# A change to a kernel

A Trainium2 kernel in raw Bass. Each change is traced through the code before it is run; then its result is given, and at the end why.

## The inputs

The reference program's inputs, by name, type and shape:

~~~text
L0_attn_x: float32 [16, 256, 128]
L0_attn_w_qkv: float32 [384, 128]
L0_attn_b_qkv: float32 [384]
L0_attn_w_o: float32 [128, 128]
L0_attn_b_o: float32 [128]
L0_ffn_Wqkv: float32 [384, 128]
L0_ffn_bqkv: float32 [384]
L0_ffn_Wo: float32 [128, 128]
L0_ffn_bo: float32 [128]
L0_ffn_g1: float32 [128]
L0_ffn_be1: float32 [128]
L0_ffn_g2: float32 [128]
L0_ffn_be2: float32 [128]
L0_ffn_Wg: float32 [8, 128]
L0_ffn_W1: float32 [8, 128, 512]
L0_ffn_b1: float32 [8, 512]
L0_ffn_W2: float32 [8, 512, 128]
L0_ffn_b2: float32 [8, 128]
~~~

## The kernel

This version passes the check below. Parts that the changes do not touch are left out, as marked.

~~~python
from contextlib import ExitStack
import concourse.bass as bass
from concourse import mybir
F32 = mybir.dt.float32
BF16 = mybir.dt.bfloat16
I32 = mybir.dt.int32
ALU = mybir.AluOpType
ACT = mybir.ActivationFunctionType
AX = mybir.AxisListType
P = 128
B1, L1 = 16, 256
H1, C1 = 16, 8
SCALE1 = 1.0 / float(P) ** 0.5
EPS = 1e-5
NT = B1 * L1 // P
# ... lines 16 to 18 left out
LAST = B1 - 1
# ... lines 20 to 22 left out
def first_layer(nc, x, w_qkv, b_qkv, w_o, b_o, ident, identh, minus_half, xs, out, kept, loads2, loaded2):
    with ExitStack() as ctx:
        def sb(name, shape, dt=F32):
            return ctx.enter_context(nc.sbuf_tensor(name, shape, dt))
        def pb(name, shape, dt=F32):
            return ctx.enter_context(nc.psum_tensor(name, shape, dt))
        def sem(name):
            return ctx.enter_context(nc.semaphore(name))
# ... lines 31 to 40 left out
        x_all = sb("x_all", [P, NT, P])
# ... lines 42 to 59 left out
        on = sb("on", [P, 2, P])
# ... lines 61 to 71 left out
        S = {n: sem(n) for n in names}
# ... lines 73 to 78 left out
        turns = {}
# ... lines 80 to 95 left out
        def keys(b, h, rows, cols):
            tile, at, i = place(h)
# ... lines 98 to 103 left out
        def queries(b, h, rows, cols):
            tile, at, _ = place(h)
# ... lines 106 to 108 left out
        def _(pe):
            T = nc.tensor
            def begin(*name):
                bank, before = turns[name]
                pe.wait_ge(S[f"free{bank}"], before)
                return bank
            bank = begin("w")
            pe.wait_ge(S["consts"], 2)
# ... lines 117 to 166 left out
            def scores(b, h):
# ... lines 168 to 171 left out
                elif h < 5:
                    pe.wait_ge(S["a_free"], 16 * B1)
# ... lines 174 to 259 left out
            pe.wait_ge(S["w_ok"], 5)
# ... lines 261 to 279 left out
        def _(dve):
# ... lines 281 to 292 left out
            def keys_in(b):
                bank, before = turns[("k", b)]
                dve.wait_ge(S[f"full{bank}"], before + 1)
# ... lines 296 to 300 left out
                dve.wait_ge(S[f"free{bank}"], before + 1)
                dve.sem_inc(S["k_ok"])
            def residual(b):
                bank, before = turns[("out", b)]
                dve.wait_ge(S[f"full{bank}"], before + 1)
                dve.wait_ge(S["xnb_ok"], b + 1)
                dve.wait_ge(S["x1_ok"], b)
                V.tensor_tensor(out=r1[:, :, :], in0=misc[bank][:, 0:2 * P].rearrange("p (c d) -> p c d", c=2),
                                in1=xnb_all[:, 2 * b:2 * b + 2, :], op=ALU.add).then_inc(S[f"free{bank}"], 1)
            def residual_stats(b):
                bank, before = turns[("out", b)]
                dve.wait_ge(S[f"free{bank}"], before + 1)
                ln_stats(1, b, r1, mv_r)
            def maxima(b, n):
                h = n ^ 2
                dve.wait_ge(S["a_full"], 16 * b + n + 1)
                if n % 8 == 0 and b >= 2:
                    bank, before = turns[("max", b - 2, n // 8)]
                    dve.wait_ge(S[f"full{bank}"], before + 1)
                V.tensor_reduce(nmax[:, b % 2, :, h], psA[:, n % 2, :].rearrange("p (c m) -> p c m", c=2),
                                AX.X, ALU.max, negate=True).then_inc(S["a_free"], 1)
            def normalise(b, hf):
# ... lines 323 to 325 left out
                bank, before = turns[("tokens", b, hf)]
                dve.wait_ge(S[f"full{bank}"], before + 1)
# ... lines 328 to 330 left out
                V.tensor_tensor(out=on[:, :, hf * 64:(hf + 1) * 64].rearrange("p c (k e) -> p c k e", e=C1),
                                in0=o[:, :, :, 0:C1],
                                in1=rden[:, :, :].unsqueeze(3).broadcast_to([P, 2, 8, C1]),
                                op=ALU.mult).then_inc(S[f"free{bank}"], 1)
# ... lines 335 to 355 left out
            for k in range(2):
                V.tensor_copy(wqk[:, k, 0, :].rearrange("p (g r) -> p g r", r=32)[:, :, 0:24]
                              .rearrange("p g (i c) -> p i g c", c=C1),
                              misc[0][:, k * P:k * P + 96].rearrange("p (i g c) -> p i g c", g=4, c=C1)
                              ).then_inc(S["w_ok"], 1)
                V.tensor_copy(wqk[:, k, 1, :].rearrange("p (g r) -> p g r", r=32)[:, :, 0:C1],
                              misc[0][:, k * P + 96:(k + 1) * P].rearrange("p (g c) -> p g c", c=C1)
                              ).then_inc(S["w_ok"], 1)
            V.tensor_copy(wvo[:, :, :].rearrange("p a d -> p (a d)"), misc[0][:, 2 * P:4 * P]).then_inc(S["w_ok"], 1)
            dve.wait_ge(S["w_ok"], 5)
# ... lines 366 to 369 left out
            dve.wait_ge(S["consts"], 2)
            V.tensor_reduce(same32[:, :], ident[:, :].rearrange("p (g r) -> p r g", r=32), AX.X,
                            ALU.add).then_inc(S["m_step"], 1)
            dve.wait_ge(S["m_step"], 1)
            V.tensor_reduce(rows_of[:, :], same32[:, 0:24].rearrange("p (i c) -> p i c", c=C1), AX.X,
                            ALU.add).then_inc(S["m_step"], 1)
            dve.wait_ge(S["m_step"], 2)
            V.tensor_tensor(rows_of[:, :], rows_of[:, :], same32[:, 24:27], ALU.add).then_inc(S["m_step"], 1)
# ... lines 378 to 390 left out
        def _(act):
            A = nc.scalar
            def ready(*name):
                bank, before = turns[name]
                act.wait_ge(S[f"full{bank}"], before + 1)
                return bank
            def turned_x(b):
# ... lines 398 to 401 left out
                A.activation(xnT[:, b % 2, :], misc[bank][:, 0:L1], ACT.Copy).then_inc(S[f"free{bank}"], 1)
# ... lines 403 to 411 left out
            def values_in(b):
                bank = ready("v", b)
                act.wait_ge(S["av_done"], count(4 * (b - SLOTS + 1)))
                A.activation(v32[:, b % SLOTS, :, :, 0:C1],
                             misc[bank][:, 0:2 * P].rearrange("p (a h c) -> p a h c", a=2, c=C1),
                             ACT.Copy).then_inc(S[f"free{bank}"], 1)
                _, before = turns[("v", b)]
                act.wait_ge(S[f"free{bank}"], before + 1)
                act.sem_inc(S["v_ok"])
            def max_rows(b, hf):
                act.wait_ge(S[f"mrow{hf}"], 32 * b)
                bank = ready("max", b, hf)
                A.activation(mT[:, hf, :], misc[bank][0:HALF, 0:L1], ACT.Copy).then_inc(S[f"free{bank}"], 1)
            def out_rows(b, hf):
# ... lines 426 to 428 left out
                A.activation(osb[:, hf, :], psO[:, :], ACT.Copy).then_inc(S["o_ev"], 1)
# ... lines 430 to 435 left out
            def iteration(i):
                here, next_, done = fits(i, 0), fits(i, 1), fits(i, -1)
                for g in range(8):
# ... lines 439 to 455 left out
                    if g == 7 and done:
# ... lines 457 to 459 left out
                        A.activation(onT[:, :], misc[bank][:, 0:L1], ACT.Identity, bias=bv_col[:, :]
# ... lines 461 to 466 left out
                queries_in(b)
                if b == 0:
                    act.wait_ge(S["v_zero"], 2)
                values_in(b)
            act.wait_ge(S["ld_v"], 32)
            max_rows(0, 0)
            for i in range(LAST + 3):
                iteration(i)
        @block.gpsimd
        def _(pool):
            G = nc.gpsimd
            G.memset(ident[:, :], 0.0).then_inc(S["consts"], 1)
            G.memset(brow[:, :, :, :], 0.0).then_inc(S["brow0"], 1)
            pool.wait_ge(S["consts"], 1)
            G.affine_select(out=ident[:, :], in_=ident[:, :], compare_op=ALU.not_equal, fill=1.0, base=0,
                            pattern=[[-1, P]], channel_multiplier=1).then_inc(S["consts"], 1)
# ... lines 483 to 487 left out
            G.memset(minus_half[:, :], -0.5).then_inc(S["consts"], 1)
            G.memset(wqk[:, :, :, :], 0.0).then_inc(S["w_zero"], 1)
            pool.wait_ge(S["consts"], 3)
            def ln_scale(kind, b, mv):
                step = f"ln{kind}_step"
                pool.wait_ge(S[f"aggr{kind}"], b + 1)
                G.tensor_scalar(ve[kind][:, :], mv[:, :, 1], EPS, None, ALU.add).then_inc(S[step], 1)
                G.tensor_scalar(nm[kind][:, :], mv[:, :, 0], -1.0, None, ALU.mult).then_inc(S[step], 1)
# ... lines 496 to 498 left out
            def norm_x(b):
                pool.wait_ge(S["xn_ok"], b)
                ln_scale(0, b, mv_x[:, 2 * b:2 * b + 2, :])
                if b >= 2:
                    bank, before = turns[("xT", b - 2)]
                    pool.wait_ge(S[f"full{bank}"], before + 1)
# ... lines 505 to 508 left out
            def add_bo(b):
                pool.wait_ge(S["xn_ok"], b + 1)
                G.tensor_tensor(xnb_all[:, 2 * b:2 * b + 2, :], xn[:, b % 2, :, :],
                                bo_row[:, :].unsqueeze(1).broadcast_to([P, 2, P]), ALU.add).then_inc(S["xnb_ok"], 1)
            def spread(b):
                pool.wait_ge(S["k_ok"], b + 1)
                pool.wait_ge(S["b_full"], count(16 * (b - SLOTS + 1)))
                G.tensor_tensor(km[:, b % SLOTS, :, :],
                                kraw[:, b % SLOTS, 0, :].unsqueeze(1).broadcast_to([P, 3, L1]),
                                rows_of[:, :].unsqueeze(2).broadcast_to([P, 3, L1]), ALU.mult).then_inc(S["km_ok"], 1)
            def add_attention(b):
# ... lines 520 to 525 left out
                G.tensor_tensor(x_all[:, 2 * b:2 * b + 2, :], nr[:, :, :], x_all[:, 2 * b:2 * b + 2, :],
                                ALU.add).then_inc(S["x1_ok"], 1)
# ... lines 528 to 551 left out
        def _(sp):
# ... lines 553 to 556 left out
            def max_rows(b, hf):
                bank, before = turns[("max", b, hf)]
                sp.wait_ge(S[f"free{bank}"], before + 1)
# ... lines 560 to 563 left out
            def x1_over(b):
                sp.wait_ge(S["x1_ok"], b + 1)
                sp.dma_start(xs[(L1 // 32) * b:(L1 // 32) * (b + 1), :, :].rearrange("p j d -> p (j d)"),
                             x_all[:, 2 * b:2 * b + 2, :].rearrange("p c d -> p (c d)")).then_inc(S["stored"], 16)
            def x1_out(b):
                sp.dma_start(out[b * L1:(b + 1) * L1, :].rearrange("(p c) d -> p c d", p=P),
                             x_all[:, 2 * b:2 * b + 2, :]).then_inc(kept, 16)
            def iteration(i):
                if fits(i, 0):
                    max_rows(i, 1)
                if fits(i, -3):
                    x1_over(i - 3)
                    x1_out(i - 3)
# ... lines 577 to 580 left out
            sp.wait_ge(S["brow0"], 1)
            for k in range(2):
                whole = b_qkv[k * P:(k + 1) * P].rearrange("(o i g c) -> o i g c", o=1, g=4, c=C1)
                to = brow[:, k, :, :].rearrange("p t (g r) -> p t g r", r=32)
                for i in range(3):
                    sp.dma_start(to[:, 0, :, i * C1:(i + 1) * C1], whole[:, i, :, :]).then_inc(S["ld_b"], 16)
                sp.dma_start(to[:, 1, :, 0:C1], whole[:, 3, :, :]).then_inc(S["ld_b"], 16)
            load_x(2)
            sp.dma_start(bv_col[:, :], b_qkv[2 * P:3 * P].rearrange("(p o) -> p o", o=1),
                         allow_slow_non_contiguous=True).then_inc(S["ld_v"], 16)
            sp.dma_start(bo_row[:, :], b_o.partition_broadcast(P)).then_inc(S["ld_v"], 16)
            load_x(3)
            for to, source in loads2:
                sp.dma_start(to, source, allow_slow_non_contiguous=True).then_inc(loaded2, 16)
            max_rows(0, 0)
            for i in range(LAST + 3):
                iteration(i)
# ... lines 598 to 604 stand in the diff
NSTEP = NT // 2
NE, DF = 8, 512
NS = (B1 * L1 + NE * (P - 1)) // P
REGION = NT * P + P
LAST_ROW = NE * REGION + (NS - NT) * P
YROW = P + 16
NPAD = NE + NS - NT
CHUNK = 8
# ... lines 613 to 626 left out
def second_attention(nc, parameters, loaded2, loads2, ident, identh, minus_half, xs, y_all, logits, w, loaded, loads,
                     y_sorted, slots, slot_i, base, sorting, sent, zeros, pad_i, padded):
    u_nat, wg_nat, u_col, rows = parameters
    with ExitStack() as ctx:
        def sb(name, shape, dt=F32):
            return ctx.enter_context(nc.sbuf_tensor(name, shape, dt))
        def pb(name):
            return ctx.enter_context(nc.psum_tensor(name, [P, 512], F32))
        uT = sb("uT", [P, 4, P])
        wgT = sb("wgT", [P, NE])
        before = sb("before", [P, P])
        every = sb("every", [P, P])
        pref = sb("pref", [P, NE])
# ... lines 640 to 643 left out
        run = [sb(f"run{k}", [P, CHUNK // 2 + CHUNK, NE]) for k in range(2)]
# ... lines 645 to 650 left out
        ends = [sb(f"ends{k}", [P, NE // 2 + NE]) for k in range(2)]
# ... lines 652 to 657 left out
        same = sb("same", [P, 8])
        mask = sb("mask", [P, P], BF16)
# ... lines 660 to 666 left out
        qT2 = sb("qT2", [P, 2, H2, L1])
# ... lines 668 to 683 left out
        psS = [pb("psS0"), pb("psS1")]
        psP = [pb("psP0"), pb("psP1")]
        names = ["passed", "wT_full", "wT_ok", "same_ok", "zeros_ok", "consts", "sorting", "mine_ok",
                 "sums_full", "sums_read", "base_ok", "slots_ok", "pads_ok", "tail", "start_ok", "owner_ok", "rows_ok", "back_ok",
                 "q_zero", "mask_ok", "xst", "xagg", "xstep", "xrs_ok", "xn2_ok", "xnb2_ok", "xy_full", "xy_read",
                 "qk_full", "q_ok", "k_ok", "vo_full", "v2_ok", "r2_ok", "s_full", "m_step", "max_ok", "p_ok",
                 "rd_ok", "pn_ok", "pt_full", "pt_ok", "al_full", "att_ok", "lg_ok", "yst", "yagg", "ystep",
                 "yln_step", "y_ok", "y_kept", "ids_ok", "biases", "b1_full", "b2_full"]
        S = {n: ctx.enter_context(nc.semaphore("l2_" + n)) for n in names}
        def has(t, lag):
            return not isinstance(t, int) or 0 <= t - lag < NSTEP
        def pipeline(iteration):
            def run():
                for t in range(NSTEP + 8):
                    iteration(t, t % 4)
            return run
# ... lines 700 to 702 left out
        @block.tensor
        def _(pe):
            T = nc.tensor
            pe.wait_ge(loaded2, 16 * len(loads2))
            for k in range(4):
                last = T.transpose(psS[0][:, k * P:(k + 1) * P], u_nat[:, k, :], ident[:, :])
# ... lines 709 to 715 stand in the diff
                pe.wait_ge(S["mine_ok"], k + 1)
                pe.wait_ge(S["sums_read"], k)
                flat = mine[:, 0:CHUNKS[k][1], :].rearrange("p j e -> p (j e)")
                T.matmul(psAL[:, SUMS:SUMS + n], before[:, :], flat, start=True, stop=True)
                T.matmul(psAL[:, SUMS + n:SUMS + 2 * n], every[:, :], flat, start=True,
                         stop=True).then_inc(S["sums_full"], 1)
            def iteration(t, m):
                if has(t, 1):
# ... lines 724 to 726 left out
                    for k in range(2):
                        last = T.matmul(psQK[:, k * L1:(k + 1) * L1], uT[:, k, :], xy[:, (m - 1) % 2, 0:L1],
                                        start=True, stop=True)
                    last.then_inc(S["qk_full"], 1)
                if has(t, 1) or has(t, 5):
                    pe.wait_ge(S["v2_ok"], count(min(t - 1, NSTEP) if isinstance(t, int) else t - 1))
                    pe.wait_ge(S["r2_ok"], count(t - 5))
                    if has(t, 1):
                        for c in range(2):
                            last = T.matmul(psVO[:, c * P:(c + 1) * P], xy[:, (m - 1) % 2, c * P:(c + 1) * P],
                                            uT[:, 2, :], start=True, stop=True)
                    if has(t, 5):
                        pe.wait_ge(S["att_ok"], count(t - 4))
                        for c in range(2):
                            last = T.matmul(psVO[:, (2 + c) * P:(3 + c) * P], attT[:, c * P:(c + 1) * P],
                                            uT[:, 3, :], start=True, stop=True)
# ... lines 743 to 748 stand in the diff
                        pe.wait_ge(S["p_ok"], count(8 * (i - 1) + 4 * c + 4))
                        for h in range(H2):
                            at = psS[c][:, h * P:(h + 1) * P]
                            T.matmul(at, identh[:, :], mask[:, :], start=True, stop=False)
                            last = T.matmul(at, qT2[:, n, h, c * P:(c + 1) * P],
                                            kT2[:, n, c * P:(c + 1) * P], start=False, stop=True)
                        last.then_inc(S["s_full"], 1)
                if has(t, 0) or has(t, 7):
                    pe.wait_ge(S["xy_read"], count(t))
                    if has(t, 0):
                        pe.wait_ge(S["xn2_ok"], count(t + 1))
                        for c in range(2):
                            last = T.transpose(psXY[:, c * P:(c + 1) * P], x2n[:, m % 2, c, :], ident[:, :])
                    if has(t, 7):
                        pe.wait_ge(S["y_ok"], count(t - 6))
                        for c in range(2):
                            last = T.transpose(psXY[:, (2 + c) * P:(3 + c) * P], yout[:, (m - 7) % 2, c, :],
                                               ident[:, :])
                    last.then_inc(S["xy_full"], 1)
                if has(t, 4) or has(t, 8):
                    pe.wait_ge(S["att_ok"], count(min(t - 4, NSTEP) if isinstance(t, int) else t - 4))
                    pe.wait_ge(S["lg_ok"], count(t - 8))
                    pe.wait_ge(S["sums_read"], sum(at < t for at in SORT_AT))
# ... lines 772 to 789 left out
                if has(t, 3):
                    i = t - 3
                    for c in range(2):
                        pe.wait_ge(S["pn_ok"], count(2 * i + c + 1))
                        pe.wait_ge(S["pt_ok"], count(2 * (i - 1) + c + 1))
                        for h in range(H2):
                            last = T.transpose(psP[c][:, h * P:(h + 1) * P], prob[:, (m - 3) % 2, c, h, :],
                                               ident[:, :])
# ... lines 798 to 801 left out
            T.transpose(psS[0][:, 0:NE * DF // P], w["b1n"][:, :], ident[0:NE * DF // P, 0:NE * DF // P]
# ... lines 803 to 806 left out
            for e in range(NE):
                to = psS[e // 4][0:1, (e % 4) * P:(e % 4 + 1) * P]
                for f in range(DF // P):
                    last = T.matmul(to, w["b1T"][:, e * 4 + f:e * 4 + f + 1], w["w2"][:, f, e * P:(e + 1) * P],
                                    start=(f == 0), stop=(f == DF // P - 1))
            last.then_inc(S["b2_full"], 1)
# ... lines 813 to 828 stand in the diff
                    V.bn_stats(st_x[:, c, :], xs_flat[:, bass.ds(i * L1 + c * P, P)]).then_inc(S["xst"], 1)
                for c in range(2):
                    dve.wait_ge(S["xst"], count(2 * i + c + 1))
                    dve.sem_inc(S["passed"])
                    last = V.bn_aggr(mv_x[:, c, :], st_x[:, c, :])
                last.then_inc(S["xagg"], 1)
            def apply_x(i, n):
# ... lines 836 to 838 left out
                for c in range(2):
                    last = V.tensor_scalar(x2n[:, n, c, :], xs_flat[:, bass.ds(i * L1 + c * P, P)],
                                           nm_x[:, c:c + 1], rs_x[:, c:c + 1], ALU.add, ALU.mult)
                last.then_inc(S["xn2_ok"], 1)
            def maxima(i, c):
                dve.wait_ge(S["s_full"], count(2 * i + c + 1))
                V.tensor_reduce(nmax2[:, c, :], psS[c][:, :].rearrange("p (h k) -> p h k", h=H2), AX.X,
# ... lines 846 to 848 left out
                V.tensor_scalar(nbias[:, c, :], nmax2[:, c, :], SCALE2, None,
                                ALU.mult).then_inc(S["max_ok"], 1)
            Z = CHUNK // 2
# ... lines 852 to 856 left out
            def mark(k):
# ... lines 858 to 860 left out
                dve.wait_ge(S["consts"], 2)
# ... lines 862 to 870 left out
            def find(k):
# ... lines 872 to 876 left out
                for step in range(steps):
                    a, b = run[step % 2], run[1 - step % 2]
                    sort_step(V.tensor_tensor(b[:, Z:Z + n, :], a[:, Z:Z + n, :],
                                              a[:, Z - 2 ** step:Z + n - 2 ** step, :], ALU.add))
                upto = run[steps % 2]
                V.tensor_tensor(place[:, 0:n, :], psAL[:, SUMS:SUMS + n * NE].rearrange("p (j e) -> p j e", e=NE),
                                upto[:, Z - 1:Z - 1 + n, :], ALU.add).then_inc(S["sums_read"], 1)
                dve.wait_ge(S["sums_read"], k + 1)
                sort_step(V.tensor_tensor(place[:, 0:n, :], place[:, 0:n, :],
                                          base[:, :].unsqueeze(1).broadcast_to([P, n, NE]), ALU.add))
                V.tensor_tensor(base[:, :], base[:, :], upto[:, Z + n - 1, :], ALU.add).then_inc(S["base_ok"], 1)
                sort_step(V.tensor_tensor(place[:, 0:n, :], place[:, 0:n, :], mine[:, 0:n, :], ALU.mult))
                dve.wait_ge(S["base_ok"], k + 1)
                sort_step(V.tensor_reduce(slots[:, first:first + n], place[:, 0:n, :], AX.X, ALU.add))
                V.tensor_copy(slot_i[:, first:first + n], slots[:, first:first + n]).then_inc(S["slots_ok"], 1)
            def finish_y(i, n, t):
                dve.wait_ge(S["yln_step"], 3 * i + 2)
                V.tensor_tensor(yg[:, :, :], yn[:, :, :], rows[:, 1:2, :].broadcast_to([P, 2, P]),
                                ALU.mult).then_inc(S["yln_step"], 1)
                dve.wait_ge(S["yln_step"], 3 * i + 3)
                dve.wait_ge(S["xy_full"], t)
                dve.wait_ge(S["y_kept"], count(i - 1))
                V.tensor_tensor(yout[:, n, :, :], yg[:, :, :], rows[:, 2:3, :].broadcast_to([P, 2, P]),
                                ALU.add).then_inc(S["y_ok"], 1)
            def iteration(t, m):
                if t in SORT_AT:
# ... lines 903 to 908 stand in the diff
                    V.tensor_scalar(kT2[:, (m - 1) % 2, :], psQK[:, L1:2 * L1], u_col[:, 1:2], None,
                                    ALU.add).then_inc(S["k_ok"], 1)
                if has(t, 0):
                    apply_x(t, m % 2)
                if has(t, 3):
                    i, n = t - 3, (m - 3) % 2
                    for c in range(2):
# ... lines 916 to 919 left out
                        V.tensor_tensor(out=prob[:, n, c, :, :], in0=prob[:, n, c, :, :],
                                        in1=rden2[:, c, :].unsqueeze(2).broadcast_to([P, H2, P]),
                                        op=ALU.mult).then_inc(S["pn_ok"], 1)
# ... lines 923 to 926 left out
                if has(t, 7):
# ... lines 928 to 930 left out
                    V.tensor_copy(y_all[:, bass.ds(i * 2, 2), 0:P], yout[:, n, :, :]).then_inc(S["y_kept"], 1)
                if late(t) and has(t, 6):
                    finish_y(t - 6, m % 2, t)
                if has(t, 5):
# ... lines 935 to 940 left out
                    V.tensor_tensor(out=r2[:, n, :, :], in0=psVO[:, L1:2 * L1].rearrange("p (c d) -> p c d", c=2),
                                    in1=y_all[:, bass.ds(i * 2, 2), 0:P], op=ALU.add).then_inc(S["r2_ok"], 1)
# ... lines 943 to 962 left out
            V.tensor_copy(pad_i[:, :], base[:, :]).then_inc(S["pads_ok"], 1)
# ... lines 964 to 977 left out
            V.tensor_scalar(hop[:, :], ends[0][:, Y:], -float(P), float(REGION), ALU.mult, ALU.add)
            for k in range(3):
                a, b = ends[k % 2], ends[1 - k % 2]
                step(V.tensor_tensor(b[:, Y:], a[:, Y:], a[:, Y - 2 ** k:Y + NE - 2 ** k], ALU.add))
            end = ends[1]
            step(V.tensor_tensor(past[:, :, :], end[:, Y:].unsqueeze(1).broadcast_to([P, NS, NE]),
                                 number[:, 0:NS].unsqueeze(2).broadcast_to([P, NS, NE]), ALU.is_le))
            step(V.tensor_tensor(hops[:, :, :], past[:, :, :], hop[:, :].unsqueeze(1).broadcast_to([P, NS, NE]),
                                 ALU.mult))
            step(V.tensor_reduce(row[:, :], hops[:, :, :], AX.X, ALU.add))
            step(V.scalar_tensor_tensor(out=row[:, :], in0=number[:, 0:NS], scalar=float(P), in1=row[:, :],
                                        op0=ALU.mult, op1=ALU.add))
            V.tensor_copy(row_i[:, :], row[:, :]).then_inc(S["rows_ok"], 1)
            step(V.tensor_reduce(owner[:, :], past[:, :, :], AX.X, ALU.add))
            step(V.tensor_scalar(owner[:, :], owner[:, :], float(NE - 1), None, ALU.min))
            V.tensor_scalar(w1_i[:, :], owner[:, :], float(DF), None, ALU.mult).then_inc(S["owner_ok"], 1)
            V.tensor_scalar(w2_i[:, :], owner[:, :], float(P), None, ALU.mult).then_inc(S["owner_ok"], 1)
            V.tensor_scalar(b1_i[:, :], owner[:, :], float(DF // P), None, ALU.mult).then_inc(S["owner_ok"], 1)
            dve.wait_ge(S["b2_full"], 1)
            dve.wait_ge(S["ids_ok"], 3)
            for k in range(2):
                V.tensor_tensor(w["b2p"][0:1, k * 512:(k + 1) * 512], psS[k][0:1, :],
                                w["b2r"][0:1, k * 512:(k + 1) * 512], ALU.add).then_inc(S["biases"], 1)
        @block.scalar
# ... lines 1002 to 1008 stand in the diff
                for h in range(H2):
                    A.activation(prob[:, n, c, h, :], psS[c][:, h * P:(h + 1) * P], ACT.Exp,
                                 bias=nbias[:, c, h:h + 1], scale=SCALE2,
# ... lines 1012 to 1017 stand in the diff
                    for h in range(H2):
                        mine = slice(C2 * h, C2 * h + C2)
                        last = A.activation(qT2[mine, (m - 1) % 2, h, :], psQK[mine, 0:L1], ACT.Identity,
                                            bias=u_col[mine, 0:1])
                    last.then_inc(S["q_ok"], 1)
                if has(t, 4):
                    i = t - 4
                    for c in range(2):
                        act.wait_ge(S["pt_full"], count(2 * i + c + 1))
                        act.wait_ge(S["al_full"], count(i))
                        A.activation(probT[:, c, :], psP[c][:, :], ACT.Copy).then_inc(S["pt_ok"], 1)
                if has(t, 0) or has(t, 7):
                    act.wait_ge(S["xy_full"], count(t + 1))
                    act.wait_ge(S["vo_full"], count(min(t - 1, NSTEP) if isinstance(t, int) else t - 1))
                    act.wait_ge(S["al_full"], count(t - 4))
                    lo, hi = (0 if has(t, 0) else L1), (2 * L1 if has(t, 7) else L1)
                    A.activation(xy[:, m % 2, lo:hi], psXY[:, lo:hi], ACT.Copy).then_inc(S["xy_read"], 1)
                if has(t, 1):
                    act.wait_ge(S["vo_full"], count(t))
                    act.wait_ge(S["al_full"], count(t - 4))
                    A.activation(v2[:, (m - 1) % 4, :, :].rearrange("p c d -> p (c d)"), psVO[:, 0:L1],
                                 ACT.Copy).then_inc(S["v2_ok"], 1)
                if has(t, 2):
                    exponentials(t - 2, m % 2, 0)
                if has(t, 4):
                    act.wait_ge(S["al_full"], count(t - 3))
                    act.wait_ge(S["vo_full"], count(t))
                    A.activation(attT[:, :], psAL[:, 0:L1], ACT.Identity, bias=u_col[:, 2:3]
# ... lines 1046 to 1050 left out
            A.activation(w["b1T"][:, :], psS[0][:, 0:NE * DF // P], ACT.Copy).then_inc(S["biases"], 1)
            A.activation(w["nb1T"][:, :], psS[0][:, 0:NE * DF // P], ACT.Copy, scale=-1.0).then_inc(S["biases"], 1)
            act.wait_ge(S["zeros_ok"], 1)
            act.wait_ge(S["pads_ok"], 1)
            for e in range(0, NE, 2):
                r = act.value_load(pad_i[0:1, e:e + 1], min_val=0, max_val=LAST_ROW - P)
                act.dma_start(y_sorted[bass.ds(r, P), :], zeros[:, e, :]).then_inc(padded, 16)
# ... lines 1058 to 1086 stand in the diff
                G.tensor_scalar(ve[:, :], mv[:, :, 1], EPS, None, ALU.add).then_inc(S[step], 1)
                G.tensor_scalar(nm[:, :], mv[:, :, 0], -1.0, None, ALU.mult).then_inc(S[step], 1)
                pool.wait_ge(S[step], count(2 * i + 2))
                return G.tensor_tensor(rs[:, :], ve[:, :], minus_half[:, :], ALU.pow)
            def ready_x(i, n):
                scale_of("xagg", "xstep", i, mv_x, ve_x, nm_x, rs_x).then_inc(S["xrs_ok"], 1)
            def add_bo(i, n):
                pool.wait_ge(S["xn2_ok"], count(i + 1))
                G.tensor_tensor(y_all[:, bass.ds(i * 2, 2), 0:P], x2n[:, n, :, :],
                                rows[:, 0:1, :].broadcast_to([P, 2, P]), ALU.add).then_inc(S["xnb2_ok"], 1)
            def send(k, first, n):
# ... lines 1098 to 1100 left out
                for j in range(lo + first, lo + first + n):
                    G.indirect_dma_start(y_sorted, bass.IndirectOffsetOnAxis(slot_i[:, j:j + 1], 0), y_all[:, j, :],
                                         None).then_inc(sent, 16)
            def finish_y(i, n, t):
                pool.wait_ge(S["yln_step"], 3 * i + 2)
                G.tensor_tensor(yg[:, :, :], yn[:, :, :], rows[:, 1:2, :].broadcast_to([P, 2, P]),
                                ALU.mult).then_inc(S["yln_step"], 1)
                pool.wait_ge(S["yln_step"], 3 * i + 3)
                pool.wait_ge(S["xy_full"], t)
                pool.wait_ge(S["y_kept"], count(i - 1))
                G.tensor_tensor(yout[:, n, :, :], yg[:, :, :], rows[:, 2:3, :].broadcast_to([P, 2, P]),
                                ALU.add).then_inc(S["y_ok"], 1)
# ... lines 1113 to 1120 stand in the diff
                    for e in range(NE):
                        last = G.memset(start[:, e:e + 1], float(e * REGION))
                    last.then_inc(S["start_ok"], 1)
                if has(t, 6):
                    i, n = t - 6, m % 2
                    if late(t):
# ... lines 1127 to 1130 left out
                    for c in range(2):
                        last = G.tensor_scalar(yn[:, c, :], r2[:, n, c, :], nm_y[:, c:c + 1], rs_y[:, c:c + 1],
                                               ALU.add, ALU.mult)
# ... lines 1134 to 1141 left out
        def _(sp):
            for to, source in loads:
                sp.dma_start(to, source, allow_slow_non_contiguous=True).then_inc(loaded, 16)
            sp.wait_ge(S["zeros_ok"], 1)
            sp.dma_start(y_sorted[NE * REGION:LAST_ROW, :].rearrange("(p n) d -> p (n d)", p=P),
                         zeros[:, NE:, :].rearrange("p n d -> p (n d)")).then_inc(padded, 16)
            sp.wait_ge(S["pads_ok"], 1)
            for e in range(1, NE, 2):
                r = sp.value_load(pad_i[0:1, e:e + 1], min_val=0, max_val=LAST_ROW - P)
                sp.dma_start(y_sorted[bass.ds(r, P), :], zeros[:, e, :]).then_inc(padded, 16)
NF = DF // P
RING = 24
WRING = 8
SIZES = [4] * 8 + [3, 2, 2]
FIRST = [sum(SIZES[:g]) for g in range(len(SIZES))]
GROUPS = len(SIZES)
# ... lines 1158 to 1169 left out
def experts(nc, w, ident, kept, sorting, sent, padded, y_sorted, out):
    with ExitStack() as ctx:
        def sb(name, shape, dt=F32):
            return ctx.enter_context(nc.sbuf_tensor(name, shape, dt))
        def pb(name):
            return [ctx.enter_context(nc.psum_tensor(f"{name}{k}", [P, 512], F32)) for k in range(2)]
# ... lines 1176 to 1180 left out
        z0 = sb("z0", [P, 2, 4, P])
        z1 = sb("z1", [P, 2, 4, P])
        z2 = sb("z2", [P, 2, 4, P])
        wz = sb("wz", [P, WRING, P])
# ... lines 1185 to 1191 left out
        names = ["consts", "t_full", "yT_ok", "own_ok", "h_full", "h_ok", "o_full", "z0_ok", "st0", "st1", "mv0",
                 "mv1", "sd0", "sd1", "inv0", "inv1", "rs0", "rs1", "z1_ok", "z2_step", "z2_ok", "w_ok"]
        names += [f"ys{r}" for r in range(RING)] + [f"put{r}" for r in range(WRING)]
        S = {n: ctx.enter_context(nc.semaphore("ex_" + n)) for n in names}
        w1_i, w2_i, b1_i, row_i = sorting
        def ends(g):
            return FIRST[g] + SIZES[g]
        def group(t):
            return next(g for g in range(GROUPS) if t < ends(g))
        def at(t, lag):
            for g in range(GROUPS):
# ... lines 1203 to 1212 stand in the diff
            T = nc.tensor
            def turn(t):
                pe.wait_ge(S[f"ys{t % RING}"], 16 * (t // RING + 1))
                if t >= 2:
                    pe.wait_ge(S["yT_ok"], t - 1)
                T.transpose(psT[t % 2][:, 0:P], ys[:, t % RING, 0:P], ident[:, :]).then_inc(S["t_full"], 1)
# ... lines 1219 to 1227 left out
            def output(t):
                g = group(t)
                k = t - FIRST[g]
# ... lines 1231 to 1235 left out
                T.matmul(to, w["top"][:, :], w["b2p"][:, bass.ds(e, P)], start=True, stop=False)
# ... lines 1237 to 1250 left out
        def _(dve):
# ... lines 1252 to 1260 left out
            def summed(g):
                n = SIZES[g]
                dve.wait_ge(S["o_full"], ends(g))
                if g >= 2:
                    dve.wait_ge(S["z1_ok"], ends(g - 2))
                V.tensor_tensor(z0[:, g % 2, 0:n, :], psO[g % 2][:, 0:n * P].rearrange("p (k d) -> p k d", d=P),
                                ys[:, FIRST[g] % RING:FIRST[g] % RING + n, 0:P], ALU.add).then_inc(S["z0_ok"], 1)
            def statistics(kind, g, ks, src):
                if ks[0] == 0:
                    dve.wait_ge(S["z0_ok" if kind == 0 else "z2_ok"], g + 1)
                    dve.wait_ge(S[f"mv{kind}"], g)
                for k in ks:
                    V.bn_stats(st[kind][:, k, :], src[:, k, :]).then_inc(S[f"st{kind}"], 1)
            def moments(kind, g):
                dve.wait_ge(S[f"st{kind}"], ends(g))
# ... lines 1276 to 1279 left out
            def scales(kind, g):
                n, s = SIZES[g], g % 2
                dve.wait_ge(S[f"sd{kind}"], g + 1)
                if g >= 2:
                    dve.wait_ge(S["w_ok" if kind else "z1_ok"], ends(g - 2))
                V.reciprocal(rs[kind][:, s, 0:n], sd[kind][:, 0:n]).then_inc(S[f"inv{kind}"], 1)
                dve.wait_ge(S[f"inv{kind}"], g + 1)
                V.scalar_tensor_tensor(out=nb[kind][:, s, 0:n], in0=mv[kind][:, 0:n, 0], scalar=-1.0,
                                       in1=rs[kind][:, s, 0:n], op0=ALU.mult, op1=ALU.mult
                                       ).then_inc(S[f"rs{kind}"], 1)
            def affine(g):
                n = SIZES[g]
                dve.wait_ge(S["z1_ok"], ends(g))
                if g >= 2:
                    dve.wait_ge(S["w_ok"], ends(g - 2))
                V.tensor_tensor(z2[:, g % 2, 0:n, :], z1[:, g % 2, 0:n, :],
                                w["g2r"][:, :].unsqueeze(1).broadcast_to([P, n, P]), ALU.mult
                                ).then_inc(S["z2_step"], 1)
                dve.wait_ge(S["z2_step"], g + 1)
                V.tensor_tensor(z2[:, g % 2, 0:n, :], z2[:, g % 2, 0:n, :],
                                w["be2r"][:, :].unsqueeze(1).broadcast_to([P, n, P]), ALU.add
                                ).then_inc(S["z2_ok"], 1)
            for t in range(STEPS):
                if t < NS:
# ... lines 1304 to 1310 stand in the diff
                    statistics(0, g, range(0, min(2, SIZES[g])), z0[:, g % 2, :, :])
                if (g := at(t, 3)) is not None:
# ... lines 1313 to 1322 stand in the diff
            A = nc.scalar
            def fetch(t):
                e = act.value_load(w1_i[0:1, t:t + 1], min_val=0, max_val=(NE - 1) * DF)
                if t >= 3:
                    act.wait_ge(S["h_full"], t - 2)
                A.activation(own[:, t % 3, :], w["w1"][:, bass.ds(e, DF)], ACT.Copy).then_inc(S["own_ok"], 1)
            def turned(t):
# ... lines 1330 to 1332 left out
                A.activation(yT[:, t % 3, :], psT[t % 2][:, 0:P], ACT.Copy).then_inc(S["yT_ok"], 1)
            def deviation(kind, g):
                n = SIZES[g]
                act.wait_ge(S["consts"], 1)
                act.wait_ge(S[f"mv{kind}"], g + 1)
                act.wait_ge(S[f"inv{kind}"], g)
                A.activation(sd[kind][:, 0:n], mv[kind][:, 0:n, 1], ACT.Sqrt, bias=eps[:, :]
                             ).then_inc(S[f"sd{kind}"], 1)
# ... lines 1341 to 1346 stand in the diff
            turned(1)
            for t in range(STEPS):
# ... lines 1349 to 1368 stand in the diff
            G = nc.gpsimd
            G.memset(eps[:, :], EPS).then_inc(S["consts"], 1)
            def put(t):
                pool.wait_ge(S["w_ok"], t + 1)
                G.indirect_dma_start(out, bass.IndirectOffsetOnAxis(ids[:, t % RING, P:P + 1], 0),
# ... lines 1374 to 1382 stand in the diff
            sp.wait_ge(padded, 16 * (NE + 1))
            for t in range(NS):
                r = sp.value_load(row_i[0:1, t:t + 1], min_val=0, max_val=LAST_ROW - P)
                if t >= RING:
                    before = t - RING
                    sp.wait_ge(S[f"put{before % WRING}"], 16 * (before // WRING + 1))
                sp.dma_start(ys[:, t % RING, :], y_sorted[bass.ds(r, P), :]).then_inc(S[f"ys{t % RING}"], 16)
            for r in range(WRING):
                sp.wait_ge(S[f"put{r}"], 16 * len(range(r, NS, WRING)))
def build_program(nc, a, out):
    with ExitStack() as ctx:
        ident = ctx.enter_context(nc.sbuf_tensor("ident", [P, P], F32))
        identh = ctx.enter_context(nc.sbuf_tensor("identh", [P, P], BF16))
        minus_half = ctx.enter_context(nc.sbuf_tensor("minus_half", [P, 2], F32))
        xs = ctx.enter_context(nc.sbuf_tensor("xs", [P, NT, P], F32))
        y_sorted = nc.dram_tensor("y_sorted", (LAST_ROW, YROW), F32).ap()
        kept = ctx.enter_context(nc.semaphore("kept"))
# ... lines 1400 to 1402 left out
        first_layer(nc, a["x"], a["w_qkv"], a["b_qkv"], a["w_o"], a["b_o"], ident, identh, minus_half, xs, out,
                    kept, loads2, loaded2)
        y_all = ctx.enter_context(nc.sbuf_tensor("y_all", [P, NT, YROW], F32))
# ... lines 1406 to 1408 left out
        base = ctx.enter_context(nc.sbuf_tensor("base", [P, NE], F32))
# ... lines 1410 to 1413 left out
        zeros = ctx.enter_context(nc.sbuf_tensor("zeros", [P, NPAD, YROW], F32))
# ... lines 1415 to 1441 left out
~~~

## The check

Each version is built for the chip and then run in the instruction-level simulator with its race detector on. The run must end, and the outputs must be finite and agree with the reference within bounds. A version can fail by a data race, a semaphore race, a deadlock, NaN or inf, wrong values, a read of memory that it has not written, or a refusal by the build. The simulator fills memory that was never written with NaN and refuses most reads of bytes that still belong to an earlier tile.

## Change 1, to the kernel above

~~~diff
--- before.py
+++ after.py
@@ -598,7 +598,6 @@
             x1_over(LAST)
             x1_out(LAST)
             sp.wait_ge(S["stored"], 16 * B1)
-            sp.wait_ge(kept, 16 * B1)
 H2, C2 = 4, 32
 S2 = B1
 SCALE2 = 1.0 / float(C2) ** 0.5
@@ -709,7 +708,6 @@
             last = T.transpose(psS[1][:, 0:NE], wg_nat[:, :], ident[0:NE, 0:NE])
             last.then_inc(S["wT_full"], 1)
             pe.wait_ge(S["wT_ok"], 2)
-            pe.wait_ge(S["mask_ok"], 1)
             def sums(k):
                 n = CHUNKS[k][1] * NE
                 pe.wait_ge(S["consts"], 2)
@@ -743,6 +741,7 @@
                     last.then_inc(S["vo_full"], 1)
                 if has(t, 2):
                     i, n = t - 2, (m - 2) % 2
+                    pe.wait_ge(S["mask_ok"], 1)
                     pe.wait_ge(S["q_ok"], count(i + 1))
                     pe.wait_ge(S["k_ok"], count(i + 1))
                     for c in range(2):
@@ -813,16 +812,14 @@
         @block.vector
         def _(dve):
             V = nc.vector
-            V.tensor_reduce(same[:, :], ident[:, :].rearrange("p (s r) -> p r s", r=8), AX.X,
-                            ALU.add).then_inc(S["same_ok"], 1)
-            dve.wait_ge(S["same_ok"], 1)
-            V.tensor_scalar(mask[:, :].rearrange("p (s r) -> p s r", r=8),
-                            same[:, :].unsqueeze(1).broadcast_to([P, S2, 8]), -1.0, 1e30, ALU.add,
-                            ALU.mult).then_inc(S["mask_ok"], 1)
-            dve.wait_ge(S["wT_full"], 1)
-            V.tensor_copy(uT[:, :, :].rearrange("p k d -> p (k d)"), psS[0][:, :]).then_inc(S["wT_ok"], 1)
-            V.tensor_copy(wgT[:, :], psS[1][:, 0:NE]).then_inc(S["wT_ok"], 1)
             dve.wait_ge(loaded2, 16 * len(loads2))
+            def make_mask():
+                V.tensor_reduce(same[:, :], ident[:, :].rearrange("p (s r) -> p r s", r=8), AX.X,
+                                ALU.add).then_inc(S["same_ok"], 1)
+                dve.wait_ge(S["same_ok"], 1)
+                V.tensor_scalar(mask[:, :].rearrange("p (s r) -> p s r", r=8),
+                                same[:, :].unsqueeze(1).broadcast_to([P, S2, 8]), -1.0, 1e30, ALU.add,
+                                ALU.mult).then_inc(S["mask_ok"], 1)
             def norm_x(i, n):
                 dve.wait_ge(S["xn2_ok"], count(i))
                 for c in range(2):
@@ -903,6 +900,8 @@
                     mark(SORT_AT[t])
                 if has(t, 0):
                     norm_x(t, m % 2)
+                if isinstance(t, int) and t == 0:
+                    make_mask()
                 if has(t, 1):
                     dve.wait_ge(S["qk_full"], count(t))
                     dve.wait_ge(S["s_full"], count(2 * (t - 1) - 2))
@@ -1002,7 +1001,9 @@
         def _(act):
             A = nc.scalar
             act.wait_ge(loaded2, 16 * len(loads2))
-            act.wait_ge(S["q_zero"], 1)
+            act.wait_ge(S["wT_full"], 1)
+            A.activation(uT[:, :, :].rearrange("p k d -> p (k d)"), psS[0][:, :], ACT.Copy).then_inc(S["wT_ok"], 1)
+            A.activation(wgT[:, :], psS[1][:, 0:NE], ACT.Copy).then_inc(S["wT_ok"], 1)
             def exponentials(i, n, c):
                 act.wait_ge(S["max_ok"], count(2 * i + c + 1))
                 act.wait_ge(S["pt_full"], count(2 * (i - 2) + c + 1))
@@ -1012,6 +1013,7 @@
                                  accum_out=den[:, n, c, h:h + 1]).then_inc(S["p_ok"], 1)
             def iteration(t, m):
                 if has(t, 1):
+                    act.wait_ge(S["q_zero"], 1)
                     act.wait_ge(S["qk_full"], count(t))
                     act.wait_ge(S["s_full"], count(2 * (t - 1) - 2))
                     act.wait_ge(S["k_ok"], count(t))
@@ -1058,29 +1060,31 @@
         @block.gpsimd
         def _(pool):
             G = nc.gpsimd
-            G.memset(zeros[:, :, :], 0.0).then_inc(S["ids_ok"], 1)
-            pool.wait_ge(S["ids_ok"], 1)
-            G.iota(zeros[:, :, P:P + 1].bitcast(I32), [[1, NPAD]], base=B1 * L1, channel_multiplier=NPAD
-                   ).then_inc(S["zeros_ok"], 1)
-            G.memset(y_all[:, :, P:], 0.0)
-            G.memset(w["b2p"][:, :], 0.0)
-            G.memset(w["top"][:, :], 0.0).then_inc(S["ids_ok"], 1)
-            pool.wait_ge(S["ids_ok"], 2)
-            G.memset(w["top"][0:1, :], 1.0).then_inc(S["ids_ok"], 1)
-            G.iota(y_all[:, :, P:P + 1].bitcast(I32), [[1, NT]], base=0, channel_multiplier=NT
-                   ).then_inc(S["ids_ok"], 1)
-            pool.wait_ge(S["ids_ok"], 4)
-            for e in range(NE):
-                G.memset(pref[:, e:e + 1], float(NE - e))
-                G.memset(base[:, e:e + 1], float(e * REGION))
-            for k in range(2):
-                G.memset(run[k][:, 0:CHUNK // 2, :], 0.0)
-            G.memset(every[:, :], 1.0).then_inc(S["consts"], 1)
-            pool.wait_ge(S["consts"], 1)
-            G.affine_select(out=before[:, :], in_=every[:, :], compare_op=ALU.is_gt, fill=0.0, base=0,
-                            pattern=[[1, P]], channel_multiplier=-1).then_inc(S["consts"], 1)
-            G.memset(qT2[:, :, :, :], 0.0).then_inc(S["q_zero"], 1)
             pool.wait_ge(loaded2, 16 * len(loads2))
+            def blank_rows():
+                G.memset(zeros[:, :, :], 0.0).then_inc(S["ids_ok"], 1)
+                pool.wait_ge(S["ids_ok"], 1)
+                G.iota(zeros[:, :, P:P + 1].bitcast(I32), [[1, NPAD]], base=B1 * L1, channel_multiplier=NPAD
+                       ).then_inc(S["zeros_ok"], 1)
+            def token_numbers():
+                G.memset(y_all[:, :, P:], 0.0)
+                G.memset(w["b2p"][:, :], 0.0)
+                G.memset(w["top"][:, :], 0.0).then_inc(S["ids_ok"], 1)
+                pool.wait_ge(S["ids_ok"], 2)
+                G.memset(w["top"][0:1, :], 1.0).then_inc(S["ids_ok"], 1)
+                G.iota(y_all[:, :, P:P + 1].bitcast(I32), [[1, NT]], base=0, channel_multiplier=NT
+                       ).then_inc(S["ids_ok"], 1)
+                pool.wait_ge(S["ids_ok"], 4)
+            def sort_constants():
+                for e in range(NE):
+                    G.memset(pref[:, e:e + 1], float(NE - e))
+                    G.memset(base[:, e:e + 1], float(e * REGION))
+                for k in range(2):
+                    G.memset(run[k][:, 0:CHUNK // 2, :], 0.0)
+                G.memset(every[:, :], 1.0).then_inc(S["consts"], 1)
+                pool.wait_ge(S["consts"], 1)
+                G.affine_select(out=before[:, :], in_=every[:, :], compare_op=ALU.is_gt, fill=0.0, base=0,
+                                pattern=[[1, P]], channel_multiplier=-1).then_inc(S["consts"], 1)
             def scale_of(agg, step, i, mv, ve, nm, rs):
                 pool.wait_ge(S[agg], count(i + 1))
                 pool.sem_inc(S["passed"])
@@ -1113,8 +1117,12 @@
             def iteration(t, m):
                 if has(t, 0):
                     ready_x(t, m % 2)
+                if isinstance(t, int) and t == 0:
+                    G.memset(qT2[:, :, :, :], 0.0).then_inc(S["q_zero"], 1)
                 if has(t, 0):
                     add_bo(t, m % 2)
+                if isinstance(t, int) and 1 <= t <= 3:
+                    (blank_rows, token_numbers, sort_constants)[t - 1]()
                 if isinstance(t, int) and t == 17:
                     for k in range(40):
                         G.memset(number[:, k:k + 1], float(k))
@@ -1203,10 +1211,7 @@
                 if t == ends(g) - 1 + lag:
                     return g
             return None
-        def members(t, lag):
-            turns = [(g, t - (ends(g) - 1 + lag)) for g in range(GROUPS)]
-            return [(g, k) for g, k in turns if 0 <= k < SIZES[g]]
-        STEPS = NS + 14
+        STEPS = NS + 11
         block = ctx.enter_context(nc.Block())
         @block.tensor
         def _(pe):
@@ -1304,7 +1309,7 @@
                     relu(t)
                 if (g := at(t, 4)) is not None:
                     scales(0, g)
-                if (g := at(t, 10)) is not None:
+                if (g := at(t, 9)) is not None:
                     scales(1, g)
                 if (g := at(t, 2)) is not None:
                     summed(g)
@@ -1313,10 +1318,13 @@
                     if SIZES[g] > 2:
                         statistics(0, g, range(2, SIZES[g]), z0[:, g % 2, :, :])
                     moments(0, g)
+                if (g := at(t, 5)) is not None:
+                    affine(g)
+                if (g := at(t, 7)) is not None:
+                    statistics(1, g, range(0, min(2, SIZES[g])), z2[:, g % 2, :, :])
                 if (g := at(t, 8)) is not None:
-                    affine(g)
-                if (g := at(t, 9)) is not None:
-                    statistics(1, g, range(SIZES[g]), z2[:, g % 2, :, :])
+                    if SIZES[g] > 2:
+                        statistics(1, g, range(2, SIZES[g]), z2[:, g % 2, :, :])
                     moments(1, g)
         @block.scalar
         def _(act):
@@ -1341,6 +1349,19 @@
             def apply(kind, g, k, to, src):
                 return A.activation(to, src, ACT.Identity, bias=nb[kind][:, g % 2, k:k + 1],
                                     scale=rs[kind][:, g % 2, k:k + 1])
+            def first_norm(g):
+                act.wait_ge(S["rs0"], g + 1)
+                if g >= 2:
+                    act.wait_ge(S["z2_step"], g - 1)
+                for k in range(SIZES[g]):
+                    apply(0, g, k, z1[:, g % 2, k, :], z0[:, g % 2, k, :]).then_inc(S["z1_ok"], 1)
+            def second_norm(g, ks):
+                for k in ks:
+                    n = FIRST[g] + k
+                    act.wait_ge(S["rs1"], g + 1)
+                    if n >= WRING:
+                        act.wait_ge(S[f"put{n % WRING}"], 16 * (n // WRING))
+                    apply(1, g, k, wz[:, n % WRING, :], z2[:, g % 2, k, :]).then_inc(S["w_ok"], 1)
             fetch(0)
             turned(0)
             fetch(1)
@@ -1349,20 +1370,15 @@
                 if t + 2 < NS:
                     fetch(t + 2)
                     turned(t + 2)
-                for g, k in members(t, 4):
-                    act.wait_ge(S["rs0"], g + 1)
-                    if g >= 2:
-                        act.wait_ge(S["z2_step"], g - 1)
-                    apply(0, g, k, z1[:, g % 2, k, :], z0[:, g % 2, k, :]).then_inc(S["z1_ok"], 1)
-                for g, k in members(t, 10):
-                    n = FIRST[g] + k
-                    act.wait_ge(S["rs1"], g + 1)
-                    if n >= WRING:
-                        act.wait_ge(S[f"put{n % WRING}"], 16 * (n // WRING))
-                    apply(1, g, k, wz[:, n % WRING, :], z2[:, g % 2, k, :]).then_inc(S["w_ok"], 1)
+                if (g := at(t, 4)) is not None:
+                    first_norm(g)
+                if (g := at(t, 9)) is not None:
+                    second_norm(g, range(0, min(2, SIZES[g])))
+                if (g := at(t, 10)) is not None:
+                    second_norm(g, range(2, SIZES[g]))
                 if (g := at(t, 3)) is not None:
                     deviation(0, g)
-                if (g := at(t, 9)) is not None:
+                if (g := at(t, 8)) is not None:
                     deviation(1, g)
         @block.gpsimd
         def _(pool):
@@ -1374,9 +1390,8 @@
                                      wz[:, t % WRING, :], None, compute_op=ALU.add
                                      ).then_inc(S[f"put{t % WRING}"], 16)
             pool.wait_ge(kept, 16 * B1)
-            for t in range(STEPS):
-                for g, k in members(t, 11):
-                    put(FIRST[g] + k)
+            for t in range(NS):
+                put(t)
         @block.sync
         def _(sp):
             sp.wait_ge(sent, 16 * NT)
~~~

### Trace

1. The hunks in order.
 - 598: `first_layer` loses `sp.wait_ge(kept, 16 * B1)` at SP's end.
 - 709/743: PE's wait on `mask_ok` moves into the score block.
 - 813/903: `mask` is built by `make_mask` at t=0; the `uT`/`wgT` copies leave DVE.
 - 1002/1012: ACT copies `uT`, `wgT` from psS; the `q_zero` wait moves to the `has(t, 1)` block.
 - 1058/1113: Pool's memsets and iotas become helpers at t=1, 2, 3; the `qT2` memset goes to t=0.
 - 1203: `members` is removed and STEPS becomes NS + 11.
 - 1304 to 1322: `scales(1)` moves to lag 9, `affine` to 5, second statistics to 7 and 8.
 - 1341 to 1368: ACT uses `first_norm` at 4, `second_norm` at 9 and 10, `deviation(1)` at 8.
 - 1374: Pool puts are a plain loop.

2. The removed `kept` wait. `x1_out(b)` is `sp.dma_start(out[...], x_all[:, 2 * b:2 * b + 2, :]).then_inc(kept, 16)`, a DMA that reads SBUF `x_all` and is counted only by `kept`. `x_all` is `sb("x_all", [P, NT, P])` in `first_layer`'s ExitStack: 32*128*4 = 16384 bytes per partition, given back when the function returns. Is some other wait standing in? The remaining line is `sp.wait_ge(S["stored"], 16 * B1)`. `stored` is raised by `x1_over`, a different DMA from `x_all` to `xs`.
 For the last batch the issue order is `x1_over(15)`, `x1_out(15)`, wait stored 256. All sixteen `x1_over` may land while `x1_out(15)` has read nothing. The Trainium skill's DMA page says that DMAs issued on one queue are not ordered in completion and that the completion semaphore is the ordering a kernel author has. A later DMA's completion can show that earlier ones have read; `x1_out(15)` has no later one under that wait. This question stays open until the next user of the bytes is found.

3. Next users of `x_all`'s bytes. After `first_layer` returns, `build_program` allocates `y_all` [P, 32, 144] fp32, 32*144*4 = 18432 bytes, then `base`, `zeros` (NS = (4096+1016)//128 = 39, NPAD = 15, 15*144*4 = 8640 bytes), then the second layer's tensors: qT2 alone is 2*4*256*4 = 8192. These come out of the released space. The lines before `x_all` (31 to 40) are left out, so its exact offset is not known, but the later tensors form a run far longer than 16 KiB from the point where the first layer's tensors began. With an offset of at most 2 KiB, `y_all` alone covers all of `x_all`.
 Writers: Pool `add_bo` into `y_all[:, bass.ds(i * 2, 2), 0:P]`, Pool memset `y_all[:, :, P:]` at t=2. What do they wait for? Pool: `loaded2`, `xagg`, `xn2_ok`. `loaded2` counts the `loads2` DMAs, issued before SP's `iteration` loop and saying nothing of `x1_out`. The only remaining wait on `kept` is `pool.wait_ge(kept, 16 * B1)` in `experts`, after the whole second layer. So a read of `x_all` by `x1_out(15)` and a write into the reused bytes have no ordering edge. Moving Pool's memsets to t=2 separates them in time only. The end of a block might synchronise engines, but an outstanding DMA is known complete through its semaphore. The finding is a data race.

4. DRAM side of the same removal. `out` is written by `x1_out` and accumulated into by `put`. `experts` still waits `kept` 256 on Pool before `put(0)`. That side closes.

5. Weights on ACT. PE transposes to psS, `wT_full` 1; ACT waits 1, copies psS[0] and psS[1], `wT_ok` reaches 2; PE waits 2 before reusing psS. ACT reading PSUM and writing fp32 SBUF is allowed. `loaded2` is waited by ACT, with no return edge to PE. Closed.

6. Mask and q_zero. DVE at t=0 runs `same_ok` 1, then `mask_ok` 1; PE first needs it at t=2. DVE still waits `loaded2`, and `ident` is complete from the first layer. ACT waits `q_zero` 1 at t=1 before writing `qT2`; Pool sets it at t=0 after `ready_x`, needing only DVE's `xagg`. Closed.

7. Pool helpers. t=1: `ids_ok` 1, `zeros_ok` 1. t=2: `ids_ok` 2, 3, 4. t=3: `consts` 1, 2. SP and ACT wait for `zeros_ok`; `mark` and PE's `sums` wait for `consts` 2. These helpers wait only on Pool's own semaphores, so they close no cycle by themselves. The SORT_AT values are left out, but waits guard the first use.

8. Experts schedule, ends 4, 8, ..., 32, 35, 37, 39. Could DVE's earlier `affine` block ACT for ever? Group 10: affine at t=43 waits `w_ok` >= ends(8) = 35. ACT does `second_norm(8, 0:2)` at 43 and `(8, 2:3)` at 44. They need `rs1` >= 9, from `scales(1, 8)` at DVE t=43, printed before affine. ACT has no other group due at 43 or 44 before that. It proceeds. Group 9: affine at 41 waits `w_ok` 32; ACT's `second_norm(7, 2:4)` is at 41, ahead of `deviation(0, 10)`. It proceeds. A middle group, 4 (ends 20): affine at 24 needs `w_ok` 12, done at ACT t=21.

9. The other counts. Deviation(1,10) at 46 needs `inv1` 10, from `scales(1, 9)` at 45. `statistics(1, 10)` at 45 needs `mv1` 10, from moments(9) at 44. `w_ok` rises in tile order, since part two of g-1 meets part one of g only for a size of 1. The last `second_norm` is at 48 with 50 steps (STEPS), its range(2, 2) empty. `put` 0 to 38 waits `w_ok` t+1. Ring: n=34 needs put2 at 64, met by put(26). Closed.

10. Weighing. The schedule changes in steps 5 to 9 hold by explicit waits. The removal of `kept` at the end of the first layer leaves the last `x1_out` read of `x_all` unordered against the second layer's writes to the reused SBUF. It depends on overlap at an offset only partly printed, yet the reuse is large. A race report on that memory is forecast ahead of anything else.

Verdict before the run: it fails with a data race (chance of passing: 24 in 100).

### Result

The version failed with a data race.

~~~text
RaceCondition: Single-core race (core 0)
WRITE(zeros) without proper synchronization with prior op READ(x_all) that updates kept to 208, but this WRITE only waited on kept >= 0. The prior op is SDMA packets on HWDGE queue of SP (qSPDynamicHW) engines 0,1,2,3,4,5,6,7,8,9,10,11,12,13,14,15 (#112 on engine 0).
Prior Instruction I-5735 :  SP DMACopy out=[dt.float32@out_set+393216:[[256, 128], [1, 256]]] in=[dt.float32@x_all_set+3072:[[4096, 128], [1, 256]]] queue=qSPDynamicHW mode=Copy oob_is_err=True cce_op=AluOpType.bypass single_packet=False ant_dge_precooked=True  update:S[kept]+=16
Current Instruction I-8791 :  PL Memset out=[dt.float32@zeros_set:[[2160, 128], [1, 2160]]] mode=Const constant=0  update:S[l2_ids_ok]++1
~~~

## Trying a fix

Steps 2 and 3 found it. `kept` 208 is 16 * 13, and offset 3072 is 12 * 256, so the read is `x1_out(12)`; the writer is `blank_rows` filling `zeros`. Restoring `sp.wait_ge(kept, 16 * B1)` orders all sixteen reads before any engine's reuse.

~~~diff
--- before.py
+++ after.py
@@ -599,4 +599,5 @@
             x1_out(LAST)
             sp.wait_ge(S["stored"], 16 * B1)
+            sp.wait_ge(kept, 16 * B1)
 H2, C2 = 4, 32
 S2 = B1
~~~

SP now ends the first layer only after `kept` reaches 256, the full count of sixteen `x1_out` DMAs, so every read of `x_all` precedes the second layer, as in the passing kernel. No allocation or count changes, and those DMAs depend on nothing later. The remaining risk is a second fault hidden behind this one, in the moved helpers or the experts schedule; the trace's counts there hold, so a pass is likely. Chance of passing: 90 in 100.

The patched version passed the check.

The pass confirms that the restored wait closes the reported race and that the rest of the change, run with it, shows no further fault; the patched version was not run on a chip. The patch cures the fault. It gives up the overlap of the last `x1_out` reads with the second layer, one line of the change, and no other printed place needs mending. No hunk was run alone.

## Why change 1 failed

The deciding rule is on the Trainium skill's DMA page: the full count of a DMA's own completion semaphore orders its accesses. In the kernel before the change, SP's wait for `kept` at 256 gave that order before the space of `x_all` was reused. Moving the memset to t=1 adds none. A chip has the same unordered pair and could store overwritten rows; no run on a chip shows whether the timing ever does so.

The trace in hindsight. The forecast before the first run was right. Steps 2 and 3 decided it: in the changed version no wait that counts the `x1_out` reads stands before the reuse of the space.

Step 10 narrows it wrongly with "leaves the last `x1_out` read": the reported read is batch 12. Step 2's "`x1_out(15)` has no later one under that wait" is true, but it follows batch 15 alone. A later `x1_over` has a destination of 8 partitions, so by the Trainium skill's rule it uses k = 8, the lowest-numbered engines, and has no share on engines 8 to 15. Batch 12's read is therefore open too.

Step 3's list of writers leaves out the reported one, the memset of `zeros`. Its "offset of at most 2 KiB" is a condition on left-out lines, and the message speaks against it. If tensors are stacked in order, the 18432-byte `y_all` ahead of `zeros` likely puts `x_all` at least 5121 bytes past the start of `y_all`. The message settles the reuse: `zeros` does overlap `x_all`. The pass of the patched version shows no second fault in the rest of the change.

To carry over. When a wait at the end of a scope is removed, list every DMA that reads or writes the scope's buffers and check that a wait orders its accesses before the released space is used again. The full count of its own completion semaphore does so. For a read, the full count of a later DMA does so too, but only if that DMA has a share on every ring that the read uses; a later DMA on the same queue may use fewer engines.
